# A change to a kernel

A Trainium2 kernel in Tile for eight cores. Each change is traced through the code before it is run; then its result is given, and at the end why.

## The inputs

The reference program's inputs, by name, type and shape, before any split over the cores:

~~~text
x: bfloat16 [32, 512, 64]
adj: bfloat16 [512, 512]
L0_gnn_weight_self: bfloat16 [64, 64]
L0_gnn_weight_neighbor: bfloat16 [64, 64]
L0_gnn_bias: bfloat16 [64]
L1_gnn_net_params: bfloat16 [8192]
L2_gnn_W: bfloat16 [64, 64]
L2_gnn_a: bfloat16 [128]
L3_gnn_Wh: bfloat16 [8, 64, 128]
L3_gnn_bh: bfloat16 [8, 128]
L3_gnn_W_out: bfloat16 [1024, 64]
L3_gnn_b_out: bfloat16 [64]
~~~

## The kernel

This version passes the check below.

~~~python
from concourse import mybir, bass
from concourse.masks import make_identity
F32 = mybir.dt.float32
BF = mybir.dt.bfloat16
F16 = mybir.dt.float16
AF = mybir.ActivationFunctionType
ALU = mybir.AluOpType
AX = mybir.AxisListType
P = 128
T = 4
N = 512
F = 64
H = 8
D = 128
NB = 4
BIG2 = -9000000000000000.0
BIG3 = -1e16
def input_shard_spec():
    return {"x": (("core_a", "core_b", "hbm"), None, None)}
def kernel(tc, ins, outs):
    nc = tc.nc
    V, S, G, PE = nc.vector, nc.scalar, nc.gpsimd, nc.tensor
    out = outs[0]
    with (
        tc.sbuf_pool(name="const", bufs=1) as cp,
        tc.sbuf_pool(name="state", bufs=1) as sp,
        tc.sbuf_pool(name="work", bufs=2) as wp,
        tc.sbuf_pool(name="small", bufs=4) as mp,
        tc.psum_pool(name="ps_s", bufs=3) as ps_s,
        tc.psum_pool(name="ps_t", bufs=2) as ps_t,
        tc.psum_pool(name="ps_a", bufs=2) as ps_a,
        tc.psum_pool(name="ps_o", bufs=1) as ps_o,
    ):
        S.preload_act_table_set("natural_log_exp_and_others")
        adjn = cp.tile([P, T, N], BF, name="adjn")
        nc.sync.dma_start(out=adjn[:], in_=ins["adj"][:, :].rearrange("(p t) m -> p t m", t=T))
        xin = cp.tile([P, NB, T, F], BF, name="xin")
        nc.scalar.dma_start(out=xin[:], in_=ins["x"][:, :, :].rearrange("b (p t) f -> p b t f", t=T))
        Wn = cp.tile([P, F], BF, name="Wn")
        Ws = cp.tile([P, F], BF, name="Ws")
        W1 = cp.tile([P, 2, F], BF, name="W1")
        npv = ins["L1_gnn_net_params"][:].rearrange("(l f g) -> f l g", l=2, f=F)
        W2 = cp.tile([F, 2, F], BF, name="W2")
        WhP = cp.tile([P, H // 2, D], BF, name="WhP")
        wv = ins["L3_gnn_Wh"][:, :, :].rearrange("(i two) c d -> two c i d", two=2)
        for h in range(2):
            sl = slice(h * F, (h + 1) * F)
            nc.sync.dma_start(out=Wn[sl, :], in_=ins["L0_gnn_weight_neighbor"][:, :])
            nc.sync.dma_start(out=Ws[sl, :], in_=ins["L0_gnn_weight_self"][:, :])
            nc.sync.dma_start(out=W1[sl, :, :], in_=npv)
            nc.sync.dma_start(out=WhP[sl, :, :], in_=wv[h])
            nc.scalar.dma_start(out=W2[:, h, :], in_=ins["L2_gnn_W"][:, :])
        b0 = cp.tile([1, 2, F], BF, name="b0")
        b0v = ins["L0_gnn_bias"][:].rearrange("(o f) -> o f", o=1)
        for h in range(2):
            nc.scalar.dma_start(out=b0[:, h, :], in_=b0v)
        a2 = cp.tile([F, 2], BF, name="a2")
        with nc.allow_non_contiguous_dma("small"):
            nc.scalar.dma_start(out=a2[:], in_=ins["L2_gnn_a"][:].rearrange("(k f) -> f k", k=2))
        bhn = cp.tile([H, D], BF, name="bhn")
        nc.scalar.dma_start(out=bhn[:], in_=ins["L3_gnn_bh"][:, :])
        Wout = cp.tile([P, H, F], BF, name="Wout")
        nc.scalar.dma_start(out=Wout[:], in_=ins["L3_gnn_W_out"][:, :].rearrange("(h d) f -> d h f", h=H))
        bout = cp.tile([P, F], BF, name="bout")
        nc.scalar.dma_start(out=bout[:], in_=ins["L3_gnn_b_out"][:].rearrange("(o f) -> o f", o=1).to_broadcast([P, F]))
        idf = cp.tile([P, P], F32, name="idf")
        make_identity(nc, idf[:])
        idb = cp.tile([P, P], BF, name="idb")
        V.tensor_copy(idb[:], idf[:])
        idh = cp.tile([P, P], F16, name="idh")
        V.tensor_copy(idh[:], idf[:])
        nid = cp.tile([P, P], BF, name="nid")
        V.tensor_scalar(nid[:], idf[:], BIG3, None, ALU.mult)
        ones = cp.tile([1, P], BF, name="ones")
        V.memset(ones[:], 1.0)
        eps = cp.tile([P, 1], F32, name="eps")
        V.memset(eps[:], 1e-5)
        def blockdiag(name, src, cols=F):
            t = cp.tile([P, 2, cols], BF, name=name)
            G.memset(t[:], 0.0)
            G.tensor_copy(t[0:F, 0, :], src[0:F, :])
            G.tensor_copy(t[F:P, 1, :], src[F:P, :])
            return t
        bWn = blockdiag("bWn", Wn)
        bWs = blockdiag("bWs", Ws)
        bW1 = [blockdiag("bW1%d" % i, W1[:, i, :]) for i in range(2)]
        adjp = cp.tile([P, T, N], BF, name="adjp")
        for t in range(T):
            V.tensor_copy(adjp[:, t, :].rearrange("p (j q) -> p j q", j=T),
                          adjn[:, t, :].rearrange("p (q j) -> p j q", j=T))
        adjT = cp.tile([P, T, N], BF, name="adjT")
        for j in range(T):
            pt = ps_t.tile([P, 2 * N], BF, name="pt")
            for t in range(T):
                PE.transpose(pt[:, t * P:(t + 1) * P], adjp[:, t, j * P:(j + 1) * P], idb[:])
            if j % 2:
                V.tensor_copy(adjT[:, j, :], pt[:, 0:N])
            else:
                S.copy(adjT[:, j, :], pt[:, 0:N])
        mask3 = cp.tile([P, T, N], F16, name="mask3")
        V.tensor_scalar(mask3[:], adjp[:], 0.0, None, ALU.is_equal)
        mask3b = cp.tile([P, T, N], BF, name="mask3b")
        V.tensor_copy(mask3b[:], mask3[:])
        adjm = cp.tile([P, T, N], BF, name="adjm")
        V.tensor_tensor(adjm[:], adjp[:], mask3b[:], ALU.add)
        mb2 = cp.tile([P, T, N], BF, name="mb2")
        V.tensor_scalar(mb2[:], adjp[:], 0.0, BIG2, ALU.is_le, ALU.mult)
        W2T = cp.tile([P, 2, F], BF, name="W2T")
        G.memset(W2T[:], 0.0)
        pt = ps_t.tile([P, 2 * N], BF, name="pt")
        PE.transpose(pt[:, 0:F], W2[:].rearrange("o k f -> o (k f)"), idb[0:F, 0:F])
        V.tensor_copy(W2T[0:F, 0, :], pt[0:F, 0:F])
        V.tensor_copy(W2T[F:P, 1, :], pt[F:P, 0:F])
        pa = ps_a.tile([P, N], F32, name="pa")
        PE.matmul(pa[:, 0:2], W2[:].rearrange("o k f -> o (k f)"), a2[:], start=True, stop=True)
        wa1 = cp.tile([P, 2], F16, name="wa1")
        V.memset(wa1[:], 0.0)
        V.tensor_copy(wa1[0:F, 0:1], pa[0:F, 0:1])
        V.tensor_copy(wa1[F:P, 1:2], pa[F:P, 0:1])
        wa2c = cp.tile([P, 1], F32, name="wa2c")
        V.tensor_copy(wa2c[:], pa[:, 1:2])
        wa2 = cp.tile([P, P], F16, name="wa2")
        V.tensor_copy(wa2[:], wa2c[:].to_broadcast([P, P]))
        bhT = cp.tile([P, H], F32, name="bhT")
        pt = ps_t.tile([P, 2 * N], BF, name="pt")
        PE.transpose(pt[:, 0:H], bhn[:], idb[0:H, 0:H])
        V.tensor_scalar(bhT[:], pt[:, 0:H], 0.99, None, ALU.mult)
        bhb = cp.tile([P, H], BF, name="bhb")
        V.tensor_copy(bhb[:], pt[:, 0:H])
        crow = cp.tile([1, F], BF, name="crow")
        pa = ps_a.tile([P, N], F32, name="pa")
        for h in range(H):
            PE.matmul(pa[0:1, 0:F], bhb[:, h:h + 1], Wout[:, h, :], start=(h == 0), stop=(h == H - 1))
        V.tensor_scalar(crow[:], pa[0:1, 0:F], 0.01, None, ALU.mult)
        M = cp.tile([P, H // 2, F], BF, name="M")
        A = cp.tile([F, H // 2, P], BF, name="A")
        for i in range(H // 2):
            pt = ps_t.tile([P, 2 * N], BF, name="pt")
            PE.transpose(pt[:, 0:P], WhP[:, i, :], idb[:])
            wt = wp.tile([P, P], BF, name="wt")
            V.tensor_copy(wt[:], pt[:, 0:P])
            pa = ps_a.tile([P, N], F32, name="pa")
            for h in range(2):
                sl = slice(h * F, (h + 1) * F)
                PE.matmul(pa[0:F, sl], wt[:, sl], wt[:, sl], start=True, stop=True)
            V.tensor_copy(A[:, i, :], pa[0:F, 0:P])
            pa = ps_a.tile([P, N], F32, name="pa")
            for h in range(2):
                sl = slice(h * F, (h + 1) * F)
                PE.matmul(pa[sl, 0:F], wt[:, sl], Wout[:, 2 * i + h, :], start=True, stop=True)
            V.tensor_scalar(M[:, i, :], pa[:, 0:F], 0.01, None, ALU.mult)
        rhs = [[cp.tile([P, 8, N], F16, name="rhs%d%d" % (k, e)) for e in range(2)] for k in range(2)]
        Z = [[cp.tile([P, N], BF, name="z%d%d" % (k, e)) for e in range(2)] for k in range(2)]
        for k in range(2):
            for e in range(2):
                dst = slice(F, P) if e == 0 else slice(0, F)
                rv = rhs[k][e][dst, :, :].rearrange("p (t o) n -> p t o n", o=2)
                for o in range(2):
                    nc.sync.dma_start(out=rv[:, :, o, :], in_=mask3[o * F:(o + 1) * F, :, :])
                lo = F if e == 0 else 0
                V.tensor_copy(Z[k][e][dst, :].rearrange("p (k n) -> p k n", n=F),
                              nid[dst, lo:lo + F].unsqueeze(1).to_broadcast([F, 8, F]))
        def layernorm(xv, hv, nb):
            g = nb * T
            s = mp.tile([P, g], F32, name="ln_s")
            V.tensor_reduce(s[:].rearrange("p (b t) -> p b t", t=T), xv, axis=AX.X, op=ALU.add)
            nm = mp.tile([P, g], F32, name="ln_m")
            V.tensor_scalar(nm[:], s[:], -1.0 / F, None, ALU.mult)
            c = wp.tile([P, g, F], F32, name="ln_c")
            cv = c[:].rearrange("p (b t) f -> p b t f", t=T)
            V.tensor_tensor(cv, xv, nm[:].rearrange("p (b t) -> p b t", t=T).unsqueeze(3).to_broadcast([P, nb, T, F]), ALU.add)
            sq = wp.tile([P, g, F], F32, name="ln_q")
            S.activation(sq[:], c[:], AF.Square)
            v = mp.tile([P, g], F32, name="ln_v")
            V.tensor_reduce(v[:], sq[:], axis=AX.X, op=ALU.add)
            lv = mp.tile([P, g], F32, name="ln_l")
            S.activation(lv[:], v[:], AF.Ln, bias=eps[:], scale=1.0 / F)
            r = mp.tile([P, g], F32, name="ln_r")
            S.activation(r[:], lv[:], AF.Exp, scale=-0.5)
            for b in range(nb):
                V.scalar_tensor_tensor(hv[:, b], c[:, b * T:(b + 1) * T, :], 0.0,
                                       r[:, b * T:(b + 1) * T].unsqueeze(2).to_broadcast([P, T, F]), ALU.max, ALU.mult)
        def transpose_pair(src, dst, idn, dt):
            pt = ps_t.tile([P, 2 * N], dt, name="pt")
            for t in range(T):
                PE.transpose(pt[:, t * P:(t + 1) * P], src[:, t, :], idn[:])
            V.tensor_copy(dst[:], pt[:, 0:N])
        def attend(p, rv):
            pts = wp.tile([P, T, T, P], F16, name="pts", bufs=2)
            for u in range(2):
                pt = ps_t.tile([P, 2 * N], F16, name="pt")
                for t in range(2):
                    for j in range(T):
                        PE.transpose(pt[:, (t * T + j) * P:(t * T + j + 1) * P], p[:, 2 * u + t, j * P:(j + 1) * P], idh[:])
                dv = pts[:, 2 * u:2 * u + 2, :, :].rearrange("p t j n -> p (t j n)")
                if u:
                    S.copy(dv, pt[:])
                else:
                    V.tensor_copy(dv, pt[:])
            po = ps_o.tile([P, T, F + 1], F32, name="po")
            for t in range(T):
                for j in range(T):
                    PE.matmul(po[:, t, :], pts[:, t, j, :], rv[:, j, :], start=(j == 0), stop=(j == T - 1))
            return po
        def normalise(po, dst):
            r = mp.tile([P, T], F32, name="rec")
            V.reciprocal(r[:], po[:, :, F])
            V.tensor_tensor(dst, po[:, :, 0:F], r[:].unsqueeze(2).to_broadcast([P, T, F]), ALU.mult)
        def adj_mul(h):
            pa = ps_a.tile([P, N], F32, name="pa")
            for j in range(T):
                PE.matmul(pa[:], h[:, j, :], adjT[:, j, :], start=(j == 0), stop=(j == T - 1))
            return pa
        def prologue(k):
            xv = xin[:, 2 * k:2 * k + 2]
            h = wp.tile([P, T, 2, F], F16, name="h")
            layernorm(xv, h[:].rearrange("p t b f -> p b t f"), 2)
            h2d = h[:].rearrange("p t b f -> p t (b f)")
            hT = wp.tile([P, N], F16, name="hT")
            transpose_pair(h2d, hT, idh, F16)
            pa = adj_mul(h2d)
            ts = wp.tile([P, N], F16, name="ts")
            S.copy(ts[:], pa[:])
            po = ps_a.tile([P, T, 2, F], F32, name="pa")
            for t in range(T):
                o = po[:, t].rearrange("p b f -> p (b f)")
                PE.matmul(o, hT[:, t * P:(t + 1) * P], bWs[:].rearrange("p b f -> p (b f)"), start=True, stop=False)
                PE.matmul(o, ts[:, t * P:(t + 1) * P], bWn[:].rearrange("p b f -> p (b f)"), start=False, stop=False)
                PE.matmul(o, ones[:], b0[:].rearrange("p b f -> p (b f)"), start=False, stop=True)
            x1 = sp.tile([P, 2, T, F], F32, name="x1_%d" % k)
            V.tensor_tensor(x1[:], xv, po[:].rearrange("p t b f -> p b t f"), ALU.add)
            h = wp.tile([P, T, 2, F], F16, name="h")
            layernorm(x1[:], h[:].rearrange("p t b f -> p b t f"), 2)
            pa = adj_mul(h[:].rearrange("p t b f -> p t (b f)"))
            ts = wp.tile([P, N], F16, name="ts")
            S.copy(ts[:], pa[:])
            po = ps_a.tile([P, T, 2, F], F32, name="pa")
            for t in range(T):
                PE.matmul(po[:, t].rearrange("p b f -> p (b f)"), ts[:, t * P:(t + 1) * P],
                          bW1[0][:].rearrange("p b f -> p (b f)"), start=True, stop=True)
            z = wp.tile([P, T, P], BF, name="z")
            S.activation(z[:], po[:].rearrange("p t b f -> p t (b f)"), AF.Relu)
            pa = adj_mul(z)
            tz = wp.tile([P, N], BF, name="tz")
            S.copy(tz[:], pa[:])
            po = ps_a.tile([P, T, 2, F], F32, name="pa")
            for t in range(T):
                PE.matmul(po[:, t].rearrange("p b f -> p (b f)"), tz[:, t * P:(t + 1) * P],
                          bW1[1][:].rearrange("p b f -> p (b f)"), start=True, stop=True)
            x2 = sp.tile([P, 2, T, F], F32, name="x2_%d" % k)
            for b in range(2):
                V.scalar_tensor_tensor(x2[:, b], po[:, :, b, :], 0.0, x1[:, b], ALU.max, ALU.add)
            h = wp.tile([P, T, 2, F], F16, name="h")
            layernorm(x2[:], h[:].rearrange("p t b f -> p b t f"), 2)
            hT = wp.tile([P, N], F16, name="hT")
            transpose_pair(h[:].rearrange("p t b f -> p t (b f)"), hT, idh, F16)
            po = ps_a.tile([P, T, 2, F], F32, name="pa")
            for t in range(T):
                PE.matmul(po[:, t].rearrange("p b f -> p (b f)"), hT[:, t * P:(t + 1) * P],
                          W2T[:].rearrange("p b f -> p (b f)"), start=True, stop=True)
            wh = wp.tile([P, 2, T, F + 1], F16, name="wh")
            G.memset(wh[:, :, :, F:F + 1], 1.0)
            S.copy(wh[:, :, :, 0:F].rearrange("p b t f -> p t b f"), po[:])
            pe1 = ps_a.tile([P, T, 2], F32, name="pa")
            for t in range(T):
                PE.matmul(pe1[:, t, :], hT[:, t * P:(t + 1) * P], wa1[:], start=True, stop=True)
            e1 = mp.tile([P, 2, T], F32, name="e1")
            V.tensor_copy(e1[:].rearrange("p b t -> p t b"), pe1[:])
            x3 = sp.tile([P, 2, T, F], F32, name="x3_%d" % k)
            for b in range(2):
                sl = slice(b * F, (b + 1) * F)
                pb = ps_a.tile([P, N], F32, name="pa")
                PE.matmul(pb[:], wa2[sl, :], hT[sl, :], start=True, stop=True)
                mx = mp.tile([P, T], F32, name="mx2")
                lg = [wp.tile([P, N], F32, name="sc", bufs=10) for t in range(T)]
                for t in range(T):
                    V.tensor_tensor_reduce(lg[t][:], pb[:], mb2[:, t, :], 1.0, -3.0e38, ALU.add, ALU.max, mx[:, t:t + 1])
                m1 = mp.tile([P, T], F32, name="m1")
                V.tensor_tensor(m1[:], mx[:], e1[:, b], ALU.add)
                m2 = mp.tile([P, T], F32, name="m2")
                V.scalar_tensor_tensor(m2[:], m1[:], 0.2, m1[:], ALU.mult, ALU.max)
                nm = mp.tile([P, T], F32, name="nm2")
                V.tensor_scalar(nm[:], m2[:], -1.0, None, ALU.mult)
                c1 = mp.tile([P, T], F32, name="c1")
                V.tensor_tensor(c1[:], e1[:, b], nm[:], ALU.add)
                c2 = mp.tile([P, T], F32, name="c2")
                V.scalar_tensor_tensor(c2[:], e1[:, b], 0.2, nm[:], ALU.mult, ALU.add)
                p = wp.tile([P, T, N], F16, name="p")
                pb2 = wp.tile([P, T, N], F16, name="p2", bufs=1)
                for t in range(T):
                    S.activation(p[:, t, :], lg[t][:], AF.Exp, bias=c1[:, t:t + 1])
                    S.activation(pb2[:, t, :], lg[t][:], AF.Exp, bias=c2[:, t:t + 1], scale=0.2)
                    V.tensor_tensor(p[:, t, :], p[:, t, :], pb2[:, t, :], ALU.max)
                o = attend(p, wh[:, b])
                hp = wp.tile([P, T, F], F32, name="hp")
                normalise(o, hp[:])
                mn = wp.tile([P, T, F], F32, name="mn")
                G.tensor_scalar(mn[:], hp[:], 0.0, None, ALU.min)
                S.activation(mn[:], mn[:], AF.Exp)
                V.scalar_tensor_tensor(x3[:, b], hp[:], 0.0, x2[:, b], ALU.max, ALU.add)
                V.scalar_tensor_tensor(x3[:, b], mn[:], -1.0, x3[:, b], ALU.add, ALU.add)
            return x3
        def softmax_rows(ps_tiles, p):
            mx = mp.tile([P, T], F32, name="mx")
            sc = [wp.tile([P, N], F32, name="sc", bufs=10) for t in range(T)]
            for t in range(T):
                V.tensor_tensor_reduce(sc[t][:], ps_tiles(t)[:], adjm[:, t, :], 1.0, -3.0e38, ALU.mult, ALU.max, mx[:, t:t + 1])
            nm = mp.tile([P, T], F32, name="nm")
            G.tensor_scalar(nm[:], mx[:], -1.0, None, ALU.mult)
            for t in range(T):
                S.activation(p[:, t, :], sc[t][:], AF.Exp, bias=nm[:, t:t + 1])
        def layer3(bi, x3):
            k = bi % 2
            h = wp.tile([P, T, F + 1], F16, name="h3")
            G.memset(h[:, :, F:F + 1], 1.0)
            layernorm(x3.unsqueeze(1), h[:, :, 0:F].unsqueeze(1), 1)
            hh = wp.tile([P, T, 2, F], F16, name="hh")
            G.tensor_copy(hh[:], h[:, :, 0:F].unsqueeze(2).to_broadcast([P, T, 2, F]))
            hT = wp.tile([P, N], F16, name="hT3")
            transpose_pair(hh[:].rearrange("p t b f -> p t (b f)"), hT, idh, F16)
            R = rhs[k]
            for e in range(2):
                sl = slice(e * F, (e + 1) * F)
                nc.sync.dma_start(out=R[e][sl, :, :], in_=hT[sl, :].unsqueeze(1).to_broadcast([F, 8, N]))
            cat = wp.tile([P, H, N], BF, name="cat")
            oTs = [wp.tile([P, N], F16, name="oT", bufs=8) for i in range(H // 2)]
            for i in range(H // 2):
                zz = Z[i % 2]
                pa = ps_a.tile([P, N], F32, name="pa")
                PE.matmul(pa[:], A[:, i, :], hT[0:F, :], start=True, stop=True)
                S.copy(zz[0][0:F, :], pa[0:F, :])
                V.tensor_copy(zz[1][F:P, :], pa[F:P, :])
                on = wp.tile([P, T, 2, F], F16, name="on")
                for e in range(2):
                    def scores(t, e=e):
                        pq = ps_s.tile([P, N], F32, name="pq")
                        for o in range(2):
                            blk = 2 * t + o
                            PE.matmul(pq[o * F:(o + 1) * F, :], zz[e][:, blk * F:(blk + 1) * F], R[e][:, blk, :], start=True, stop=True)
                        return pq
                    p = wp.tile([P, T, N], F16, name="p")
                    softmax_rows(scores, p)
                    po = attend(p, h)
                    normalise(po, on[:, :, e, :])
                oT = oTs[i]
                transpose_pair(on[:].rearrange("p t b f -> p t (b f)"), oT, idh, F16)
                for e in range(2):
                    sl = slice(e * F, (e + 1) * F)
                    pa = ps_a.tile([P, N], F32, name="pa")
                    PE.matmul(pa[:], WhP[sl, i, :], oT[sl, :], start=True, stop=True)
                    hd = 2 * i + e
                    S.activation(cat[:, hd, :], pa[:], AF.Relu, bias=bhT[:, hd:hd + 1], scale=0.99)
            ph = ps_a.tile([P, T, F], F32, name="pa")
            for t in range(T):
                tl = slice(t * P, (t + 1) * P)
                PE.matmul(ph[:, t, :], ones[:], crow[:], start=True, stop=False)
                for i in range(H // 2):
                    PE.matmul(ph[:, t, :], oTs[i][:, tl], M[:, i, :], start=False, stop=False)
                for hd in range(H):
                    PE.matmul(ph[:, t, :], cat[:, hd, tl], Wout[:, hd, :], start=False, stop=(hd == H - 1))
            hl = wp.tile([P, T, 3, F], BF, name="hl")
            V.tensor_copy(hl[:, :, 0, :], ph[:])
            V.tensor_tensor(hl[:, :, 1, :], ph[:], hl[:, :, 0, :], ALU.subtract)
            G.tensor_copy(hl[:, :, 2, :], hl[:, :, 0, :])
            hv = wp.tile([P, T, F + 1], BF, name="hv")
            G.memset(hv[:, :, F:F + 1], 1.0)
            G.tensor_copy(hv[:, :, 0:F], hl[:, :, 0, :])
            t1 = wp.tile([P, N], BF, name="t1")
            transpose_pair(hl[:, :, 0:2, :].rearrange("p t b f -> p t (b f)"), t1, idb, BF)
            t2 = wp.tile([P, N], BF, name="t2")
            transpose_pair(hl[:, :, 1:3, :].rearrange("p t b f -> p t (b f)"), t2, idb, BF)
            def scores2(t):
                pq = ps_s.tile([P, N], F32, name="pq")
                tl = slice(t * P, (t + 1) * P)
                PE.matmul(pq[:], nid[:], mask3b[:, t, :], start=True, stop=False)
                PE.matmul(pq[:], t1[0:F, tl], t1[0:F, :], start=False, stop=False)
                PE.matmul(pq[:], t1[:, tl], t2[:], start=False, stop=True)
                return pq
            p = wp.tile([P, T, N], F16, name="p")
            softmax_rows(scores2, p)
            po = attend(p, hv)
            y = wp.tile([P, T, F], F32, name="y")
            normalise(po, y[:])
            V.tensor_tensor(y[:], y[:], bout[:].unsqueeze(1).to_broadcast([P, T, F]), ALU.add)
            yl = wp.tile([P, T, F], F32, name="yl")
            V.scalar_tensor_tensor(yl[:], y[:], 0.01, y[:], ALU.mult, ALU.max)
            ob = wp.tile([P, T * F], BF, name="ob")
            V.tensor_tensor(ob[:].rearrange("p (t f) -> p t f", t=T), yl[:], x3, ALU.add)
            return ob
        ov = out[:, :, :].rearrange("(r b) (p t) f -> b p r (t f)", b=NB, t=T)
        for k in range(2):
            x3 = prologue(k)
            for b in range(2):
                ob = layer3(2 * k + b, x3[:, b])
                ev = wp.tile([P, 8, T * F], BF, name="ev")
                with tc.collective(replica_groups=[list(range(8))], shared_outs=[ev[:]], sems=1) as cc:
                    (recv,) = cc.sems
                    inc = cc.remote_dma_broadcast_einops(ev[:], ob[:], remote_sem=recv, repeat="R p f -> S p R f")
                    cc.wait_inc(recv, 16, acquire=[ev[:]])
                nc.sync.dma_start(out=ov[2 * k + b], in_=ev[:])
~~~

## The check

Each version is built for the chip and then run in the instruction-level simulator with its race detector on. The run must end, and the outputs must be finite and agree with the reference within bounds. A version can fail by a data race, a semaphore race, a deadlock, NaN or inf, wrong values, a read of memory that it has not written, or a refusal by the build. The simulator fills memory that was never written with NaN and refuses most reads of bytes that still belong to an earlier tile. Tile gives a tile its slot at its first write; tiles of one tag take their slots in the order in which the code first writes them, while other ready work may be reordered; a deadlock over slots is found when the kernel is built.

## Change 1, to the kernel above

~~~diff
--- before.py
+++ after.py
@@ -26,8 +26,7 @@
         tc.sbuf_pool(name="state", bufs=1) as sp,
         tc.sbuf_pool(name="work", bufs=2) as wp,
         tc.sbuf_pool(name="small", bufs=4) as mp,
-        tc.psum_pool(name="ps_s", bufs=3) as ps_s,
-        tc.psum_pool(name="ps_t", bufs=2) as ps_t,
+        tc.psum_pool(name="ps_s", bufs=5) as ps_s,
         tc.psum_pool(name="ps_a", bufs=2) as ps_a,
         tc.psum_pool(name="ps_o", bufs=1) as ps_o,
     ):
@@ -90,7 +89,7 @@
                           adjn[:, t, :].rearrange("p (q j) -> p j q", j=T))
         adjT = cp.tile([P, T, N], BF, name="adjT")
         for j in range(T):
-            pt = ps_t.tile([P, 2 * N], BF, name="pt")
+            pt = ps_a.tile([P, 2 * N], BF, name="pa")
             for t in range(T):
                 PE.transpose(pt[:, t * P:(t + 1) * P], adjp[:, t, j * P:(j + 1) * P], idb[:])
             if j % 2:
@@ -107,7 +106,7 @@
         V.tensor_scalar(mb2[:], adjp[:], 0.0, BIG2, ALU.is_le, ALU.mult)
         W2T = cp.tile([P, 2, F], BF, name="W2T")
         G.memset(W2T[:], 0.0)
-        pt = ps_t.tile([P, 2 * N], BF, name="pt")
+        pt = ps_a.tile([P, 2 * N], BF, name="pa")
         PE.transpose(pt[:, 0:F], W2[:].rearrange("o k f -> o (k f)"), idb[0:F, 0:F])
         V.tensor_copy(W2T[0:F, 0, :], pt[0:F, 0:F])
         V.tensor_copy(W2T[F:P, 1, :], pt[F:P, 0:F])
@@ -122,7 +121,7 @@
         wa2 = cp.tile([P, P], F16, name="wa2")
         V.tensor_copy(wa2[:], wa2c[:].to_broadcast([P, P]))
         bhT = cp.tile([P, H], F32, name="bhT")
-        pt = ps_t.tile([P, 2 * N], BF, name="pt")
+        pt = ps_a.tile([P, 2 * N], BF, name="pa")
         PE.transpose(pt[:, 0:H], bhn[:], idb[0:H, 0:H])
         V.tensor_scalar(bhT[:], pt[:, 0:H], 0.99, None, ALU.mult)
         bhb = cp.tile([P, H], BF, name="bhb")
@@ -135,7 +134,7 @@
         M = cp.tile([P, H // 2, F], BF, name="M")
         A = cp.tile([F, H // 2, P], BF, name="A")
         for i in range(H // 2):
-            pt = ps_t.tile([P, 2 * N], BF, name="pt")
+            pt = ps_a.tile([P, 2 * N], BF, name="pa")
             PE.transpose(pt[:, 0:P], WhP[:, i, :], idb[:])
             wt = wp.tile([P, P], BF, name="wt")
             V.tensor_copy(wt[:], pt[:, 0:P])
@@ -181,26 +180,31 @@
                 V.scalar_tensor_tensor(hv[:, b], c[:, b * T:(b + 1) * T, :], 0.0,
                                        r[:, b * T:(b + 1) * T].unsqueeze(2).to_broadcast([P, T, F]), ALU.max, ALU.mult)
         def transpose_pair(src, dst, idn, dt):
-            pt = ps_t.tile([P, 2 * N], dt, name="pt")
+            pt = ps_a.tile([P, 2 * N], dt, name="pa")
             for t in range(T):
                 PE.transpose(pt[:, t * P:(t + 1) * P], src[:, t, :], idn[:])
             V.tensor_copy(dst[:], pt[:, 0:N])
-        def attend(p, rv):
-            pts = wp.tile([P, T, T, P], F16, name="pts", bufs=2)
+        def transpose_p(p, dma):
+            pts = wp.tile([P, T * T, P], F16, name="pts", bufs=3)
+            if dma:
+                nc.sync.dma_start_transpose(out=pts[:], in_=p[:].rearrange("p t m -> p (t m)"))
+                return pts
             for u in range(2):
-                pt = ps_t.tile([P, 2 * N], F16, name="pt")
-                for t in range(2):
-                    for j in range(T):
-                        PE.transpose(pt[:, (t * T + j) * P:(t * T + j + 1) * P], p[:, 2 * u + t, j * P:(j + 1) * P], idh[:])
-                dv = pts[:, 2 * u:2 * u + 2, :, :].rearrange("p t j n -> p (t j n)")
+                pt = ps_s.tile([P, 2 * N], F16, name="pq")
+                for c in range(8):
+                    t, j = 2 * u + c // T, c % T
+                    PE.transpose(pt[:, c * P:(c + 1) * P], p[:, t, j * P:(j + 1) * P], idh[:])
+                dv = pts[:, 8 * u:8 * u + 8, :].rearrange("p c n -> p (c n)")
                 if u:
                     S.copy(dv, pt[:])
                 else:
                     V.tensor_copy(dv, pt[:])
+            return pts
+        def attend(pts, rv):
             po = ps_o.tile([P, T, F + 1], F32, name="po")
             for t in range(T):
                 for j in range(T):
-                    PE.matmul(po[:, t, :], pts[:, t, j, :], rv[:, j, :], start=(j == 0), stop=(j == T - 1))
+                    PE.matmul(po[:, t, :], pts[:, t * T + j, :], rv[:, j, :], start=(j == 0), stop=(j == T - 1))
             return po
         def normalise(po, dst):
             r = mp.tile([P, T], F32, name="rec")
@@ -267,89 +271,106 @@
             e1 = mp.tile([P, 2, T], F32, name="e1")
             V.tensor_copy(e1[:].rearrange("p b t -> p t b"), pe1[:])
             x3 = sp.tile([P, 2, T, F], F32, name="x3_%d" % k)
-            for b in range(2):
-                sl = slice(b * F, (b + 1) * F)
-                pb = ps_a.tile([P, N], F32, name="pa")
-                PE.matmul(pb[:], wa2[sl, :], hT[sl, :], start=True, stop=True)
-                mx = mp.tile([P, T], F32, name="mx2")
-                lg = [wp.tile([P, N], F32, name="sc", bufs=10) for t in range(T)]
-                for t in range(T):
-                    V.tensor_tensor_reduce(lg[t][:], pb[:], mb2[:, t, :], 1.0, -3.0e38, ALU.add, ALU.max, mx[:, t:t + 1])
-                m1 = mp.tile([P, T], F32, name="m1")
-                V.tensor_tensor(m1[:], mx[:], e1[:, b], ALU.add)
-                m2 = mp.tile([P, T], F32, name="m2")
-                V.scalar_tensor_tensor(m2[:], m1[:], 0.2, m1[:], ALU.mult, ALU.max)
-                nm = mp.tile([P, T], F32, name="nm2")
-                V.tensor_scalar(nm[:], m2[:], -1.0, None, ALU.mult)
-                c1 = mp.tile([P, T], F32, name="c1")
-                V.tensor_tensor(c1[:], e1[:, b], nm[:], ALU.add)
-                c2 = mp.tile([P, T], F32, name="c2")
-                V.scalar_tensor_tensor(c2[:], e1[:, b], 0.2, nm[:], ALU.mult, ALU.add)
-                p = wp.tile([P, T, N], F16, name="p")
-                pb2 = wp.tile([P, T, N], F16, name="p2", bufs=1)
-                for t in range(T):
-                    S.activation(p[:, t, :], lg[t][:], AF.Exp, bias=c1[:, t:t + 1])
-                    S.activation(pb2[:, t, :], lg[t][:], AF.Exp, bias=c2[:, t:t + 1], scale=0.2)
-                    V.tensor_tensor(p[:, t, :], p[:, t, :], pb2[:, t, :], ALU.max)
-                o = attend(p, wh[:, b])
-                hp = wp.tile([P, T, F], F32, name="hp")
-                normalise(o, hp[:])
-                mn = wp.tile([P, T, F], F32, name="mn")
-                G.tensor_scalar(mn[:], hp[:], 0.0, None, ALU.min)
-                S.activation(mn[:], mn[:], AF.Exp)
-                V.scalar_tensor_tensor(x3[:, b], hp[:], 0.0, x2[:, b], ALU.max, ALU.add)
-                V.scalar_tensor_tensor(x3[:, b], mn[:], -1.0, x3[:, b], ALU.add, ALU.add)
-            return x3
-        def softmax_rows(ps_tiles, p):
-            mx = mp.tile([P, T], F32, name="mx")
-            sc = [wp.tile([P, N], F32, name="sc", bufs=10) for t in range(T)]
-            for t in range(T):
-                V.tensor_tensor_reduce(sc[t][:], ps_tiles(t)[:], adjm[:, t, :], 1.0, -3.0e38, ALU.mult, ALU.max, mx[:, t:t + 1])
-            nm = mp.tile([P, T], F32, name="nm")
-            G.tensor_scalar(nm[:], mx[:], -1.0, None, ALU.mult)
-            for t in range(T):
-                S.activation(p[:, t, :], sc[t][:], AF.Exp, bias=nm[:, t:t + 1])
-        def layer3(bi, x3):
-            k = bi % 2
-            h = wp.tile([P, T, F + 1], F16, name="h3")
+            return x2, hT, wh, e1, x3
+        def l2_front(st, b, dma):
+            x2, hT, wh, e1, x3 = st
+            sl = slice(b * F, (b + 1) * F)
+            pb = ps_a.tile([P, N], F32, name="pa")
+            PE.matmul(pb[:], wa2[sl, :], hT[sl, :], start=True, stop=True)
+            mx = mp.tile([P, T], F32, name="mx2")
+            lg = [wp.tile([P, N], F32, name="lg", bufs=5) for t in range(T)]
+            for t in range(T):
+                V.tensor_tensor_reduce(lg[t][:], pb[:], mb2[:, t, :], 1.0, -3.0e38, ALU.add, ALU.max, mx[:, t:t + 1])
+            m1 = mp.tile([P, T], F32, name="m1")
+            V.tensor_tensor(m1[:], mx[:], e1[:, b], ALU.add)
+            m2 = mp.tile([P, T], F32, name="m2")
+            V.scalar_tensor_tensor(m2[:], m1[:], 0.2, m1[:], ALU.mult, ALU.max)
+            c1 = mp.tile([P, T], F32, name="c1")
+            V.tensor_tensor(c1[:], e1[:, b], m2[:], ALU.subtract)
+            c2 = mp.tile([P, T], F32, name="c2")
+            V.scalar_tensor_tensor(c2[:], e1[:, b], 0.2, m2[:], ALU.mult, ALU.subtract)
+            p = wp.tile([P, T, N], F16, name="p", bufs=3)
+            pb2 = wp.tile([P, T, N], F16, name="p2", bufs=1)
+            for t in range(T):
+                S.activation(p[:, t, :], lg[t][:], AF.Exp, bias=c1[:, t:t + 1])
+                S.activation(pb2[:, t, :], lg[t][:], AF.Exp, bias=c2[:, t:t + 1], scale=0.2)
+                V.tensor_tensor(p[:, t, :], p[:, t, :], pb2[:, t, :], ALU.max)
+            return transpose_p(p, dma)
+        def l2_back(st, b, pts):
+            x2, hT, wh, e1, x3 = st
+            o = attend(pts, wh[:, b])
+            hp = wp.tile([P, T, F], F32, name="hp")
+            normalise(o, hp[:])
+            mn = wp.tile([P, T, F], F32, name="mn")
+            G.tensor_scalar(mn[:], hp[:], 0.0, None, ALU.min)
+            S.activation(mn[:], mn[:], AF.Exp)
+            V.scalar_tensor_tensor(x3[:, b], hp[:], 0.0, x2[:, b], ALU.max, ALU.add)
+            V.scalar_tensor_tensor(x3[:, b], mn[:], -1.0, x3[:, b], ALU.add, ALU.add)
+        def softmax_rows(ps_tile, p):
+            for t in range(T):
+                pq = ps_tile(t)
+                mx = mp.tile([P, 1], F32, name="mx", bufs=8)
+                V.tensor_tensor_reduce(pq[:], pq[:], adjm[:, t, :], 1.0, -3.0e38, ALU.mult, ALU.max, mx[:])
+                nm = mp.tile([P, 1], F32, name="nm", bufs=8)
+                G.tensor_scalar(nm[:], mx[:], -1.0, None, ALU.mult)
+                S.activation(p[:, t, :], pq[:], AF.Exp, bias=nm[:])
+        class Batch:
+            pass
+        def l3_start(bi, x3):
+            B = Batch()
+            B.bi, B.x3 = bi, x3
+            h = wp.tile([P, T, F + 1], F16, name="h3", bufs=3)
             G.memset(h[:, :, F:F + 1], 1.0)
             layernorm(x3.unsqueeze(1), h[:, :, 0:F].unsqueeze(1), 1)
             hh = wp.tile([P, T, 2, F], F16, name="hh")
             G.tensor_copy(hh[:], h[:, :, 0:F].unsqueeze(2).to_broadcast([P, T, 2, F]))
             hT = wp.tile([P, N], F16, name="hT3")
             transpose_pair(hh[:].rearrange("p t b f -> p t (b f)"), hT, idh, F16)
-            R = rhs[k]
+            B.R = rhs[bi % 2]
             for e in range(2):
                 sl = slice(e * F, (e + 1) * F)
-                nc.sync.dma_start(out=R[e][sl, :, :], in_=hT[sl, :].unsqueeze(1).to_broadcast([F, 8, N]))
-            cat = wp.tile([P, H, N], BF, name="cat")
-            oTs = [wp.tile([P, N], F16, name="oT", bufs=8) for i in range(H // 2)]
-            for i in range(H // 2):
-                zz = Z[i % 2]
-                pa = ps_a.tile([P, N], F32, name="pa")
-                PE.matmul(pa[:], A[:, i, :], hT[0:F, :], start=True, stop=True)
-                S.copy(zz[0][0:F, :], pa[0:F, :])
-                V.tensor_copy(zz[1][F:P, :], pa[F:P, :])
-                on = wp.tile([P, T, 2, F], F16, name="on")
-                for e in range(2):
-                    def scores(t, e=e):
-                        pq = ps_s.tile([P, N], F32, name="pq")
-                        for o in range(2):
-                            blk = 2 * t + o
-                            PE.matmul(pq[o * F:(o + 1) * F, :], zz[e][:, blk * F:(blk + 1) * F], R[e][:, blk, :], start=True, stop=True)
-                        return pq
-                    p = wp.tile([P, T, N], F16, name="p")
-                    softmax_rows(scores, p)
-                    po = attend(p, h)
-                    normalise(po, on[:, :, e, :])
-                oT = oTs[i]
-                transpose_pair(on[:].rearrange("p t b f -> p t (b f)"), oT, idh, F16)
+                nc.sync.dma_start(out=B.R[e][sl, :, :], in_=hT[sl, :].unsqueeze(1).to_broadcast([F, 8, N]))
+            B.h, B.hT = h, hT
+            B.cat = wp.tile([P, H, N], BF, name="cat")
+            B.oT = [wp.tile([P, N], F16, name="oT", bufs=8) for i in range(H // 2)]
+            B.on = {}
+            return B
+        def l3_q(B, i):
+            zz = Z[i % 2]
+            pa = ps_a.tile([P, N], F32, name="pa")
+            PE.matmul(pa[:], A[:, i, :], B.hT[0:F, :], start=True, stop=True)
+            zs = wp.tile([P, N], BF, name="zs")
+            S.copy(zs[:], pa[:])
+            G.tensor_copy(zz[0][0:F, :], zs[0:F, :])
+            G.tensor_copy(zz[1][F:P, :], zs[F:P, :])
+        def head_front(B, hd, dma):
+            i, e = hd // 2, hd % 2
+            zz = Z[i % 2]
+            def scores(t):
+                pq = ps_s.tile([P, N], F32, name="pq")
+                for o in range(2):
+                    blk = 2 * t + o
+                    PE.matmul(pq[o * F:(o + 1) * F, :], zz[e][:, blk * F:(blk + 1) * F], B.R[e][:, blk, :], start=True, stop=True)
+                return pq
+            p = wp.tile([P, T, N], F16, name="p", bufs=3)
+            softmax_rows(scores, p)
+            return transpose_p(p, dma)
+        def head_back(B, hd, pts):
+            i, e = hd // 2, hd % 2
+            po = attend(pts, B.h)
+            if e == 0:
+                B.on[i] = wp.tile([P, T, 2, F], F16, name="on")
+            normalise(po, B.on[i][:, :, e, :])
+            if e == 1:
+                transpose_pair(B.on[i][:].rearrange("p t b f -> p t (b f)"), B.oT[i], idh, F16)
                 for e in range(2):
                     sl = slice(e * F, (e + 1) * F)
                     pa = ps_a.tile([P, N], F32, name="pa")
-                    PE.matmul(pa[:], WhP[sl, i, :], oT[sl, :], start=True, stop=True)
-                    hd = 2 * i + e
-                    S.activation(cat[:, hd, :], pa[:], AF.Relu, bias=bhT[:, hd:hd + 1], scale=0.99)
+                    PE.matmul(pa[:], WhP[sl, i, :], B.oT[i][sl, :], start=True, stop=True)
+                    h2 = 2 * i + e
+                    S.activation(B.cat[:, h2, :], pa[:], AF.Relu, bias=bhT[:, h2:h2 + 1], scale=0.99)
+        def out_front(B, dma):
+            cat, oTs = B.cat, B.oT
             ph = ps_a.tile([P, T, F], F32, name="pa")
             for t in range(T):
                 tl = slice(t * P, (t + 1) * P)
@@ -365,6 +386,7 @@
             hv = wp.tile([P, T, F + 1], BF, name="hv")
             G.memset(hv[:, :, F:F + 1], 1.0)
             G.tensor_copy(hv[:, :, 0:F], hl[:, :, 0, :])
+            B.hv = hv
             t1 = wp.tile([P, N], BF, name="t1")
             transpose_pair(hl[:, :, 0:2, :].rearrange("p t b f -> p t (b f)"), t1, idb, BF)
             t2 = wp.tile([P, N], BF, name="t2")
@@ -376,25 +398,67 @@
                 PE.matmul(pq[:], t1[0:F, tl], t1[0:F, :], start=False, stop=False)
                 PE.matmul(pq[:], t1[:, tl], t2[:], start=False, stop=True)
                 return pq
-            p = wp.tile([P, T, N], F16, name="p")
+            p = wp.tile([P, T, N], F16, name="p", bufs=3)
             softmax_rows(scores2, p)
-            po = attend(p, hv)
+            return transpose_p(p, dma)
+        def out_back(B, pts, ob):
+            po = attend(pts, B.hv)
             y = wp.tile([P, T, F], F32, name="y")
             normalise(po, y[:])
-            V.tensor_tensor(y[:], y[:], bout[:].unsqueeze(1).to_broadcast([P, T, F]), ALU.add)
+            G.tensor_tensor(y[:], y[:], bout[:].unsqueeze(1).to_broadcast([P, T, F]), ALU.add)
             yl = wp.tile([P, T, F], F32, name="yl")
             V.scalar_tensor_tensor(yl[:], y[:], 0.01, y[:], ALU.mult, ALU.max)
-            ob = wp.tile([P, T * F], BF, name="ob")
-            V.tensor_tensor(ob[:].rearrange("p (t f) -> p t f", t=T), yl[:], x3, ALU.add)
-            return ob
-        ov = out[:, :, :].rearrange("(r b) (p t) f -> b p r (t f)", b=NB, t=T)
-        for k in range(2):
-            x3 = prologue(k)
-            for b in range(2):
-                ob = layer3(2 * k + b, x3[:, b])
-                ev = wp.tile([P, 8, T * F], BF, name="ev")
-                with tc.collective(replica_groups=[list(range(8))], shared_outs=[ev[:]], sems=1) as cc:
-                    (recv,) = cc.sems
-                    inc = cc.remote_dma_broadcast_einops(ev[:], ob[:], remote_sem=recv, repeat="R p f -> S p R f")
-                    cc.wait_inc(recv, 16, acquire=[ev[:]])
-                nc.sync.dma_start(out=ov[2 * k + b], in_=ev[:])
+            V.tensor_tensor(ob.rearrange("p (t f) -> p t f", t=T), yl[:], B.x3, ALU.add)
+        obs = [sp.tile([P, NB - 1, T * F], BF, name="ob0"), sp.tile([P, 1, T * F], BF, name="ob1")]
+        ov = out[:, :, :].rearrange("(r b) (p t) f -> p r b (t f)", b=NB, t=T)
+        def exchange(ob, b0, nb):
+            ev = sp.tile([P, 8, nb * T * F], BF, name="ev%d" % b0)
+            with tc.collective(replica_groups=[list(range(8))], shared_outs=[ev[:]], sems=1) as cc:
+                (recv,) = cc.sems
+                cc.remote_dma_broadcast_einops(ev[:], ob[:].rearrange("p b f -> p (b f)"), remote_sem=recv, repeat="R p f -> S p R f")
+                cc.wait_inc(recv, 16, acquire=[ev[:]])
+            for b in range(nb):
+                nc.sync.dma_start(out=ov[:, :, b0 + b, :], in_=ev[:, :, b * T * F:(b + 1) * T * F])
+        pending = []
+        def step(front, back):
+            r = front()
+            while pending:
+                pending.pop(0)()
+            pending.append(lambda: back(r))
+        def flush():
+            while pending:
+                pending.pop(0)()
+        st = {0: prologue(0)}
+        Bs = {}
+        def l2_unit(b, dma):
+            s_ = st[b // 2]
+            step(lambda: l2_front(s_, b % 2, dma), lambda r: l2_back(s_, b % 2, r))
+        def out_unit(b, dma):
+            ob = obs[b // (NB - 1)][:, b % (NB - 1), :]
+            step(lambda: out_front(Bs[b], dma), lambda r: out_back(Bs[b], r, ob))
+        l2_unit(0, True)
+        l2_unit(1, True)
+        flush()
+        for b in range(NB):
+            dma = b < NB - 1
+            if b not in Bs:
+                Bs[b] = l3_start(b, st[b // 2][4][:, b % 2])
+                l3_q(Bs[b], 0)
+            for hd in range(H):
+                if hd % 2 == 0 and hd < H - 2:
+                    l3_q(Bs[b], hd // 2 + 1)
+                if hd == 6 and b < NB - 1:
+                    Bs[b + 1] = l3_start(b + 1, st[(b + 1) // 2][4][:, (b + 1) % 2])
+                    l3_q(Bs[b + 1], 0)
+                step(lambda: head_front(Bs[b], hd, dma), lambda r, B=Bs[b], hd=hd: head_back(B, hd, r))
+                if hd == 2 and b > 0:
+                    out_unit(b - 1, True)
+                if b == 0 and hd == 2:
+                    st[1] = prologue(1)
+                if b == 0 and hd in (4, 5):
+                    l2_unit(hd - 2, True)
+                if b == NB - 1 and hd == 4:
+                    exchange(obs[0], 0, NB - 1)
+        out_unit(NB - 1, False)
+        flush()
+        exchange(obs[1], NB - 1, 1)
~~~

### Trace

1. Hunks in order.
 - Pools: `ps_t` goes, and `ps_s` grows from 3 to 5 buffers.
 - Setup transposes and `transpose_pair` move to tag `pa` of `ps_a`.
 - `attend` splits. `transpose_p` either calls `dma_start_transpose` or runs PE transposes through tag `pq`; `pts` has 3 buffers.
 - The layer-2 loop becomes `l2_front`/`l2_back`; tag `sc` (10) is replaced by `lg` (5); `nm2` goes; `p` has 3 buffers.
 - `softmax_rows` works in place in PSUM, with [P,1] `mx`/`nm` at 8 buffers.
 - `layer3` becomes `l3_start`, `l3_q` (new tile `zs`), `head_front`, `head_back`, `out_front`, `out_back`.
 - `ob` and `ev` move from `wp` to `sp`, as `ob0`, `ob1`, `ev0`, `ev3`; there are two exchanges, not four.
 - A one-deep pipeline `step`/`pending` orders everything.

2. PSUM banks. Before: 3+2+2+1 = 8. After: 5+2+1 = 8. A `pt` of [P,1024] at two bytes is 2048 bytes, one bank; `po` of [P,4,65] F32 is 1040 bytes. The eight banks hold.

3. Can two `pa` slots deadlock? In setup, `pt` is consumed by `V.tensor_copy(wt[:], pt[:, 0:P])` before the first `pa` of that trip is needed. In `out_front`, `ph` holds one slot until `hl[:, :, 1, :]` is written, then `t1` and `t2` transpose in turn. In `l2_front`, `pb` is released after four reductions that need no other `pa`. Each holder is released by work that needs no third slot.

4. `pq`, five slots. Each score tile is written by PE, rewritten by V and read by the Exp. With `dma` false, `pt` of tag `pq` is written after the four Exps that make `p`, and is drained by V or S. Nothing holds a `pq` while waiting for a later one.

5. In-place reduction: `V.tensor_tensor_reduce(pq[:], pq[:], adjm[:, t, :], ...)`. It has one PSUM input and one SBUF input, and its output is fp32 in PSUM. The PSUM page of the Trainium skill allows one PSUM tensor input for VectorE and requires 4-byte writes, so it is legal. Input and output addresses are identical, element for element. The GpSimd step reads `mx` in SBUF only.

6. DMA transpose layout. `in_` is [128, 2048] with column t*512 + j*128 + m. Chunk c = t*4+j must hold [m, n], and `pts[:, t * T + j, :]` is read that way. The dtype is F16, two bytes; the destination is SBUF. All transposes issue from `nc.sync`, one stream. The lowering of this call is not printed.

7. Transposes beside remote writes. Heads of b=3 have `dma = b < NB - 1` false. `out_unit(2, True)` runs at b=3, hd=2; its back pops at hd=3; `exchange(obs[0], 0, NB - 1)` follows at hd=4 and reads `ob0`, which depends on that transpose. So a core's data send follows its last transpose. Tile serialises transposes against remote sends. Arrival from a faster peer is governed by the collective's unseen ready protocol, so nothing is claimed there.

8. Z reuse. `l3_q(B,0)` fills Z[0]; at hd=0, i=1 fills Z[1]; at hd=2, i=2 fills Z[0] after the fronts of heads 0 and 1; at hd=4, i=3 fills Z[1] after heads 2 and 3; at hd=6 the next batch's i=0 fills Z[0] after heads 4 and 5. Every reader precedes its overwrite in code, so Tile tracks the WAR. `rhs[bi % 2]` alternates, and batch b's heads are all fronted before batch b+2 starts.

9. State order. `l2_unit(0)`, `l2_unit(1)` and `flush()` complete `x3_0`. `prologue(1)` is at b=0, hd=2; units 2 and 3 are at hd=4 and 5; unit 3's back pops in the hd=6 step. `l3_start(1)` at hd=6 reads `x3_0[:, 1]`. `l3_start(2)` comes in b=1. No unwritten read appears.

10. Closures. `back(r)` captures per call; `B=Bs[b], hd=hd` are defaults; `out_unit` uses its own `b`. Head 7's back pops at the next batch's head 0, before `out_unit(b-1)` at hd=2, so `cat` and `oT` are complete. Values: c1 = e1 - m2 and c2 = 0.2*e1 - m2 match the old sums. `ov[:, :, b0 + b, :]` is [P,8,256], equal to the `ev` slice.

11. SBUF space, bytes per partition; const is unchanged. Seven adjacency/mask tiles of 4096 = 28672; `rhs` 32768; `Z` 4096; `xin` 2048; `WhP`, `Wout`, `A`, four block diagonals at 1024 each = 4096; `idf` and `M` 1024; `W1`, `W2`, `b0`, `bhn`, `idb`, `idh`, `nid`, `ones`, `W2T`, `wa2` at 256 = 2560; `Wn`, `Ws`, `bout`, `crow` = 512; six tiny tiles padded to 32 = 192. Sum 75968.

12. Work pool after.
 - `pts` 12288, `p` 12288, `p2` 4096, `lg` 10240, `cat` 16384, `oT` 8192: 63488.
 - `ln_c`, `ln_q`: 8192.
 - Sixteen tags at 2×1024 (`h hT ts z tz hp mn hh hT3 zs on t1 t2 y yl` are fifteen): corrected next.

13. Fifteen tags at 2048 = 30720. `wt` 512, `wh` 2112, `h3` 1632, `hl` 3072, `hv` 1088 = 8416. Work total: 63488+8192+30720+8416 = 110816.

14. State after: six x tiles 12288; `ob0` 1536, `ob1` 512; `ev0` 8*768*2 = 12288; `ev3` 4096. Sum 30720. Small: twelve tags at 4×32 and two at 8×32 = 2048. Grand total 75968+110816+30720+2048 = 219552.

15. Limit. The SBUF page of the Trainium skill gives 224 KiB active, about 208 KiB (212992) after the 16 KiB descriptor scratch. The total exceeds that by 6560. Cross-check with the old kernel: work 119488, state 12288, small 1920, const 75968 = 209664, which fits by about 3200. The diff drops 10240 net from `sc`/`lg` but adds 4096 (`pts`), 4096 (`p`), 2048 (`zs`), 544 (`h3`), 128 (small) and 9216 net for `ob`/`ev`: a net 9888, and 209664+9888 = 219552. The two sums agree.

16. Could sharing rescue it? All pools stay open in one `with`, and each tag holds its own slots, so `ev0` cannot reuse `adjn` or `x1_0`. The total would fit only if the full scratch were not reserved.

17. Weighing: dataflow, banks, slots and layouts close. The space total is the one fault, met at build before anything runs. The forecast is a refusal for lack of SBUF space. The remaining doubt is whether this build reserves the full scratch.

Verdict before the run: the build refuses it (chance of passing: 36 in 100).

### Result

The version was refused by the build.

~~~text
ValueError: Not enough space for pool "work" with 108.21875 kb per partition, max_allocated=0 in MemoryType.SB. There was 103.65625 kb per partition left
Pool allocated at kernel.py:34
~~~

## Trying a fix

Steps 13 and 15 found it: pool "work" asks 108.21875 kb, step 13's 110816 bytes, but const and state left 103.65625 kb, 106144 bytes. It lacks 4672 bytes, and "small" then adds 2048, so a repair must free 6720.

~~~diff
--- before.py
+++ after.py
@@ -279,5 +279,5 @@
             PE.matmul(pb[:], wa2[sl, :], hT[sl, :], start=True, stop=True)
             mx = mp.tile([P, T], F32, name="mx2")
-            lg = [wp.tile([P, N], F32, name="lg", bufs=5) for t in range(T)]
+            lg = [wp.tile([P, N], F32, name="lg", bufs=4) for t in range(T)]
             for t in range(T):
                 V.tensor_tensor_reduce(lg[t][:], pb[:], mb2[:, t, :], 1.0, -3.0e38, ALU.add, ALU.max, mx[:, t:t + 1])
@@ -333,5 +333,5 @@
             B.h, B.hT = h, hT
             B.cat = wp.tile([P, H, N], BF, name="cat")
-            B.oT = [wp.tile([P, N], F16, name="oT", bufs=8) for i in range(H // 2)]
+            B.oT = [wp.tile([P, N], F16, name="oT", bufs=5) for i in range(H // 2)]
             B.on = {}
             return B
@@ -388,7 +388,7 @@
             G.tensor_copy(hv[:, :, 0:F], hl[:, :, 0, :])
             B.hv = hv
-            t1 = wp.tile([P, N], BF, name="t1")
+            t1 = wp.tile([P, N], BF, name="t1", bufs=1)
             transpose_pair(hl[:, :, 0:2, :].rearrange("p t b f -> p t (b f)"), t1, idb, BF)
-            t2 = wp.tile([P, N], BF, name="t2")
+            t2 = wp.tile([P, N], BF, name="t2", bufs=1)
             transpose_pair(hl[:, :, 1:3, :].rearrange("p t b f -> p t (b f)"), t2, idb, BF)
             def scores2(t):
@@ -404,8 +404,8 @@
         def out_back(B, pts, ob):
             po = attend(pts, B.hv)
-            y = wp.tile([P, T, F], F32, name="y")
+            y = wp.tile([P, T, F], F32, name="y", bufs=1)
             normalise(po, y[:])
             G.tensor_tensor(y[:], y[:], bout[:].unsqueeze(1).to_broadcast([P, T, F]), ALU.add)
-            yl = wp.tile([P, T, F], F32, name="yl")
+            yl = wp.tile([P, T, F], F32, name="yl", bufs=1)
             V.scalar_tensor_tensor(yl[:], y[:], 0.01, y[:], ALU.mult, ALU.max)
             V.tensor_tensor(ob.rearrange("p (t f) -> p t f", t=T), yl[:], B.x3, ALU.add)
~~~

Freed: `lg` 2048, `oT` 3072, and `t1`, `t2`, `y`, `yl` 4096, in all 9216 bytes, 2496 beyond need. Only `oT[0]` of the next batch is written before `out_front` reads the four old ones, so five slots do; every other reused slot has its readers earlier in the code. The risk left is a fault hidden so far: the DMA transpose's layout, or transposes near the exchange. Chance of passing: 72 in 100.

The patched version read memory that it had not written, or went out of bounds.

~~~text
concourse.bass_interp.WorkerFailure: Worker process crashed during simulation: 1 (exit code 1), 2 (exit code 1), 3 (exit code 1), 4 (exit code 1), 5 (exit code 1), 6 (exit code 1), 7 (exit code 1), 8 (exit code 1)
Worker 1 raised RuntimeError: Attempt to read data for sbuf tensor oT_2628 (id: 544) accessed memory that's potentially conflicting with
- oT_1940 (line 335, id: 415)
(The other workers' errors are in this exception's `raised`, and on stderr.)
~~~

### A second try, on top of the first

The space fault of the first try is gone: the build passes, and a fault that it hid shows. The message names a read of `oT_2628` on bytes still held by `oT_1940`, so the tile read was not yet written. `step` calls `front()` before it pops `pending`. After the last loop trip `pending` still holds the back of batch 3's head 7, which alone writes `B.oT[3]` and `cat` for heads 6 and 7. `out_unit(NB - 1, False)` calls `out_front` first, which reads both. The tile named is therefore likely batch 3's `oT[3]`. Earlier batches escape: their `out_unit` follows three steps of the next batch. More `oT` slots would not supply the write. The repair must run head 7's back before this front; a `flush()` there does it and leaves the other overlaps alone.

~~~diff
--- before.py
+++ after.py
@@ -460,4 +460,5 @@
                 if b == NB - 1 and hd == 4:
                     exchange(obs[0], 0, NB - 1)
+        flush()
         out_unit(NB - 1, False)
         flush()
~~~

With the flush, `oT[3]` and the last two heads of `cat` are written before `out_front` reads them, and the final flush still runs `out_back` before the second exchange. Space and slot counts do not change, and no other front reads what a pending back writes. The failing read lay near the end of the kernel, so most of it likely ran; output values and the race detector's view of the exchanges stay unproven. Chance of passing: 82 in 100.

The patched version passed the check.

The pass confirms the two patches together: the pools fit, and head 7's back now writes before `out_front` reads; the patched version was not run on a chip. Both faults are cured for the check. The `flush()` orders only what `out_front` needs, though head 7's back no longer follows that front. The smaller counts give up spare slots in six tags. No run tested any of those cuts alone. By the count, the `oT` cut is needed with these others: without its 3072 bytes the rest free 6144, short of 6720. The 2496 bytes beyond need would let the `lg` cut, or any two of the four 1024-byte cuts, be taken back.

## Why change 1 failed

All pools of the one `with` stay open together and each takes fixed space, a tag costing `bufs` times its largest tile. That rule comes from the code and the message; the limit near 208 KiB is on the Trainium skill's SBUF page. Before the change the total was 209664 bytes, which fitted.

The second fault has its own rule: every tile that a front reads and does not write itself must be written by code that stands before that front, and a pending back does not. Slot tracking orders accesses that the code has already made; it cannot supply a write that comes later in the code. The old `layer3` was safe because it wrote all of `cat` and `oTs` in its head loop before it used them in `ph`.

On a chip. The build refuses this version, so no program exists and nothing reaches a chip.

The trace in hindsight. Steps 11 to 15 decided the refusal, and the work total in step 13 equals the message exactly. If the limit is 212992, the message implies 106848 bytes before `work` against 106688 counted, a gap of 160 that the printed code does not explain; the shortfall is then 6720, not step 15's 6560.

Step 10 is false where it says "Head 7's back pops at the next batch's head 0" and concludes that "`cat` and `oT` are complete". Batch 3 has no next batch. Step 9's "No unwritten read appears" holds only for the state tiles it traces. Step 17's "The space total is the one fault" and its claim that the dataflow closes fall with it, as the first try's run shows.

Step 12's sixteen tags were corrected to fifteen in the same line and counted in step 13. The refusal settles the doubt about reserved scratch. The pass bears out step 6's layout for the check; how arrivals from a faster peer are kept from a core's transposes, left open in step 7, stays open.

To carry over. When a change adds buffers per tag or moves tiles to a pool that never recycles them, add up all SBUF pools in bytes against about 208 KiB. In a pipeline whose step runs the new front before the pending back, trace the last trip separately, where no following step drains it before a front reads what it writes.
